# A change to a kernel

A Trainium2 kernel in raw Bass. Each change is traced through the code before it is run; then its result is given, and at the end why.

## The inputs

From the reference program:

~~~python
kernel_name = 'mk_gnn_preln_d4_gnn_r32_ae6f91'
~~~

The reference program's inputs, by name, type and shape:

~~~text
x: float32 [96, 1024]
src: int32 [1536]
dst: int32 [1536]
edge_type_5: int32 [1536]
edge_weight: float32 [1536]
L0_gnn_edge_type_weights: float32 [4]
L0_gnn_wq: float32 [1024, 1024]
L0_gnn_bq: float32 [1024]
L0_gnn_wk: float32 [1024, 1024]
L0_gnn_bk: float32 [1024]
L0_gnn_wv: float32 [1024, 1024]
L0_gnn_bv: float32 [1024]
L0_gnn_wiq: float32 [1024, 1024]
L0_gnn_biq: float32 [1024]
L0_gnn_wik: float32 [1024, 1024]
L0_gnn_bik: float32 [1024]
L0_gnn_wiv: float32 [1024, 1024]
L0_gnn_biv: float32 [1024]
L0_gnn_wo: float32 [1024, 1024]
L0_gnn_bo: float32 [1024]
L1_gnn_bias: float32 [1024]
L2_gnn_W: float32 [1024, 1024]
L2_gnn_b: float32 [1024]
L3_gnn_W1: float32 [1024, 256]
L3_gnn_b1: float32 [256]
L3_gnn_W2: float32 [256, 1024]
L3_gnn_b2: float32 [1024]
~~~

## The kernel

This version passes the check below.

~~~python
from contextlib import ExitStack
import concourse.bass as bass
from concourse import mybir
N = 96
D = 1024
H = 16
DH = D // H
MID = 256
E = 1536
P = 128
KT = D // P
EC = E // P
HALF = 512
ETYPES = 4
EPS = 1e-5
SCALE = DH ** -0.5
NEG = 1.0e30
TPC = 2
CW = TPC * D
STORED = ["q", "k", "v", "iq", "ik", "iv", "o", "W"]
STATIONARY = ["q", "k", "iq", "ik", "v", "iv"]
SPLIT = ["o", "W"]
CPL = KT // TPC
NCHUNK = len(STORED) * CPL + 2
def chunks_of(name):
    return [(name, i) for i in range(CPL)]
WHOLE = [c for name in STATIONARY for c in chunks_of(name)]
PARTED = [c for name in SPLIT for c in chunks_of(name)] + [("W1", 0), ("W2", 0)]
LOADS = WHOLE + PARTED
RAW_RING = 6
SPLIT_RING = 5
IN_FLIGHT = 3
WARM_UP = 12
KEEP_BUSY = (5, 4)
ROWS = N + 1
def gnn_kernel(nc, x, weights, bias_t, bias_rows, b1_row, edge_cols, edge_w, edge_rows, type_w, out):
    f32, f32r, bf16, i32 = (mybir.dt.float32, mybir.dt.float32r, mybir.dt.bfloat16, mybir.dt.int32)
    ALU = mybir.AluOpType
    ACT = mybir.ActivationFunctionType
    AX = mybir.AxisListType
    ctx = ExitStack()
    with ctx:
        def sb(name, shape, dt=f32):
            return ctx.enter_context(nc.sbuf_tensor(name, shape, dt))
        def sem(name):
            return ctx.enter_context(nc.semaphore(name))
        raw = sb("raw", [P, RAW_RING, CW])
        w_hi = sb("w_hi", [P, SPLIT_RING, CW], f32r)
        w_lo = sb("w_lo", [P, SPLIT_RING, CW], f32r)
        set_a, set_b = ((sb(f"{n}_hi", [P, KT, N], f32r), sb(f"{n}_lo", [P, KT, N], f32r))
                        for n in ("set_a", "set_b"))
        parts_of = {"attn": set_b, "ah2": set_a, "ah3": set_b, "ag": set_a}
        h_t = sb("h_t", [P, KT, N])
        q_t = sb("q_t", [P, KT, N])
        k_t = sb("k_t", [P, KT, N])
        xa = sb("xa", [ROWS, D])
        x_hi = sb("x_hi", [ROWS, D], f32r)
        x_lo = sb("x_lo", [ROWS, D], f32r)
        u = sb("u", [N, D])
        arena = sb("arena", [P, 4096])
        dst_oh = sb("dst_oh", [P, EC, 2, N], bf16)
        src_w = sb("src_w", [P, EC, 3, N], bf16)
        src_oh = arena[:, 0:EC * N // 2].bitcast(bf16).rearrange("p (c n) -> p c n", c=EC)
        probs = arena[0:N, 0:1536].rearrange("p (h m) -> p h m", h=H)
        q2t = arena[:, 1536:2304].rearrange("p (k n) -> p k n", k=KT)
        k2t = arena[:, 2304:3072].rearrange("p (k n) -> p k n", k=KT)
        probs_t = arena[0:N, 1536:3072].rearrange("p (h m) -> p h m", h=H)
        v2 = arena[0:N, 3072:4096]
        erow_i = arena[0:2, 1024:1024 + E].bitcast(i32)
        pick_x = sb("pick_x", [ROWS, N], f32r)
        pick_b = sb("pick_b", [DH + 1, 2, N], f32r)
        b_rows = xa[0:DH + 1, :]
        b_parts = sb("b_parts", [DH + 1, D], f32r)
        thirds = sb("thirds", [N, DH + 1])
        sum_r = sb("sum_r", [DH + 1, N], f32r)
        bt = sb("bt", [P, 6, KT])
        b1 = sb("b1", [1, MID])
        ecol_i = sb("ecol_i", [P, 3, EC], i32)
        ecol = sb("ecol", [P, 3, EC])
        ew = sb("ew", [P, EC])
        ew_parts = sb("ew_parts", [P, 3, EC], bf16)
        ew_rest = sb("ew_rest", [P, 2, EC])
        erow = arena[0:2, 3328:3328 + E // 2].bitcast(bf16)
        coef = sb("coef", [2, P], bf16)
        cell = sb("cell", [P, EC])
        later = sb("later", [P, P], bf16)
        junk = arena[:, 2560:2560 + E // 2].bitcast(bf16)
        n_later = sb("n_later", [P, EC])
        digit = sb("digit", [P, EC])
        tw = sb("tw", [P, ETYPES])
        spa = sb("spa", [P, ETYPES])
        spb = sb("spb", [P, ETYPES])
        sp = sb("sp", [P, ETYPES])
        code = sb("code", [P, EC])
        vtmp = sb("vtmp", [P, EC])
        vtmp2 = sb("vtmp2", [P, EC])
        iota_i = arena[:, 640:640 + N].bitcast(i32)
        iota = sb("iota", [P, N])
        ident = sb("ident", [P, P])
        ones = sb("ones", [P, N])
        eps_t = sb("eps_t", [P, 1])
        table = sb("table", [P, 1])
        stats = sb("stats", [N, 4, 4, 6])
        mv = sb("mv", [N, 4, 2])
        std = sb("std", [N, 4])
        rstd = sb("rstd", [N, 4])
        cnt = sb("cnt", [N, 2, N])
        deg = sb("deg", [N, 2])
        dsq = sb("dsq", [N, 2])
        dinv = sb("dinv", [N, 2])
        half_a = sb("half_a", [N, 2, N])
        a2t = sb("a2t", [N, N])
        a3t = sb("a3t", [N, N])
        a_s = sb("a_s", [N, N])
        w96t = sb("w96t", [N, N])
        mask = sb("mask", [N, N])
        cls = sb("cls", [N, N])
        cls_i = sb("cls_i", [N, N], i32)
        mtmp = sb("mtmp", [N, N])
        nmx = sb("nmx", [N, H])
        sm = sb("sm", [N, H])
        rs = sb("rs", [N, H])
        minus_mean = sm[:, 0:4]
        u1t = sb("u1t", [N, N])
        hid = u[:, 0:MID]
        ps = ctx.enter_context(nc.psum_tensor("ps", [P, 8, HALF], f32))
        def place(h):
            return 4 * (2 * (h // 8) + h % 2) + h % 8 // 2
        def v2_ps(b):
            return ps[0:N, 4 + b, MID:HALF]
        def v2_heads(b):
            return v2[:, b * MID:(b + 1) * MID]
        def yt_ps(i, b):
            return ps[:, 2 * i + b, 0:4 * N].rearrange("p (k n) -> p k n", k=4)
        PARTS = [(0, MID, MID + HALF), (1, MID + HALF, D), (2, 0, MID)]
        SL = [slice(a, b) for _, a, b in PARTS]
        def part_of(kt):
            return next(i for i, (_, a, b) in enumerate(PARTS) if a <= kt * P < b)
        def part_ps(i):
            bank, a, b = PARTS[i]
            return ps[0:N, bank, 0:b - a]
        raw_in = [sem(f"raw_in{i}") for i in range(RAW_RING)]
        hi_done = sem("hi_done")
        lo_done = sem("lo_done")
        whole_used = sem("whole_used")
        parted_used = sem("parted_used")
        consts = sem("consts")
        S = {}
        def ev(name):
            if name not in S:
                S[name] = sem(name)
            return S[name]
        y_slot = {"q": 0, "k": 1, "iq": 0, "ik": 1, "v": 0, "iv": 1}
        block = ctx.enter_context(nc.Block())
        def raw_slot(c):
            return LOADS.index(c) % RAW_RING
        def wait_raw(eng, c):
            eng.wait_ge(raw_in[raw_slot(c)], 16 * (LOADS.index(c) // RAW_RING + 1))
        def split_index(c):
            return PARTED.index(c)
        def released(c):
            name, i = c
            if i == CPL - 1:
                return ev({"o": "o_part"}[name]), {"o": 3}[name]
            return parted_used, sum(1 for n, j in PARTED[:split_index(c) + 1] if j < CPL - 1)
        def stored(c):
            name, i = c
            return NCHUNK - 2 + ["W1", "W2"].index(name) if name in ("W1", "W2") else STORED.index(name) * CPL + i
        def columns(tile):
            return slice(0, CW) if tile is None else slice(tile * D, (tile + 1) * D)
        bias_of = {"q": 0, "k": 1, "v": 2, "iq": 3, "ik": 4, "iv": 5}
        NCONST = 5 + EC
        @block.sync
        def _(sp_):
            sp_.dma_start(xa[0:N, :], x).then_inc(ev("x_in"), 16)
            for n, c in enumerate(LOADS):
                if n >= RAW_RING:
                    old = LOADS[n - RAW_RING]
                    if old in WHOLE:
                        sp_.wait_ge(whole_used, WHOLE.index(old) + 1)
                    else:
                        sp_.wait_ge(lo_done, TPC * (split_index(old) + 1))
                if IN_FLIGHT <= n < len(WHOLE):
                    wait_raw(sp_, LOADS[n - IN_FLIGHT])
                sp_.dma_start(raw[:, raw_slot(c), :], weights[stored(c)]).then_inc(raw_in[raw_slot(c)], 16)
                if c == ("iq", 1):
                    sp_.wait_ge(ev("x_parts"), 1)
                    for r in (0, 32):
                        sp_.dma_start(b_rows[r:r + 4, :], bias_rows).then_inc(ev("b_in"), 16)
                    sp_.dma_start(b_rows[DH:DH + 1, :], bias_rows[2:3, :]).then_inc(ev("b_in"), 16)
            sp_.wait_ge(ev("result"), 2)
            sp_.dma_start(out[:, MID:D], xa[0:N, MID:D]).then_inc(ev("stored0"), 16)
            sp_.wait_ge(ev("stored0"), 16)
        @block.gpsimd
        def _(pool):
            pool.iota(iota_i, pattern=[[1, N]], base=0, channel_multiplier=0).then_inc(consts, 1)
            pool.memset(ident[:], 0.0).then_inc(consts, 1)
            pool.memset(later[:], 1.0).then_inc(consts, 1)
            pool.wait_ge(consts, 3)
            pool.affine_select(out=ident[:], in_=ident[:], compare_op=ALU.not_equal, fill=1.0, base=0,
                               pattern=[[-1, P]], channel_multiplier=1).then_inc(consts, 1)
            pool.affine_select(out=later[:], in_=later[:], compare_op=ALU.is_gt, fill=0.0, base=0,
                               pattern=[[1, P]], channel_multiplier=-1).then_inc(consts, 1)
            for c in range(EC):
                pool.memset(digit[:, c:c + 1], 16.0 ** c).then_inc(consts, 1)
            pool.wait_ge(ev("ecol_f"), 1)
            step = ev("code_step")
            steps = [0]
            def chained(ins):
                steps[0] += 1
                ins.then_inc(step, 1)
                pool.wait_ge(step, steps[0])
            for t in range(ETYPES + 1):
                k = (t - 1) % ETYPES
                dst = code if t == 0 else vtmp
                chained(pool.tensor_scalar(dst[:], ecol[:, 2, :], float(t), 2.0 ** k, ALU.is_equal, ALU.mult))
                if t:
                    chained(pool.tensor_tensor(code[:], code[:], vtmp[:], ALU.add))
            pool.wait_ge(consts, NCONST)
            chained(pool.tensor_tensor(code[:], code[:], digit[:], ALU.mult))
            pool.wait_ge(ev("ew_in"), 16)
            chained(pool.tensor_copy(ew_parts[:, 0, :], ew[:]))
            chained(pool.tensor_tensor(ew_rest[:, 0, :], ew[:], ew_parts[:, 0, :], ALU.subtract))
            chained(pool.tensor_copy(ew_parts[:, 1, :], ew_rest[:, 0, :]))
            chained(pool.tensor_tensor(ew_rest[:, 1, :], ew_rest[:, 0, :], ew_parts[:, 1, :], ALU.subtract))
            chained(pool.tensor_copy(ew_parts[:, 2, :], ew_rest[:, 1, :]))
            pool.wait_ge(ev("onehots"), 2)
            for i in range(3):
                pool.tensor_tensor(src_w[:, :, i, :], src_oh,
                                   ew_parts[:, i, :].unsqueeze(2).broadcast_to((P, EC, N)),
                                   ALU.mult).then_inc(ev("edge_rows"), 1)
            pool.wait_ge(ev("last"), 1)
            chained(pool.tensor_tensor(code[:], code[:], n_later[:], ALU.mult))
            pool.tensor_tensor(dst_oh[:, :, 1, :], dst_oh[:, :, 0, :],
                               code[:].unsqueeze(2).broadcast_to((P, EC, N)), ALU.mult).then_inc(ev("edge_rows"), 1)
            pool.wait_ge(ev("present"), 1)
            pool.wait_ge(ev("classes"), 1)
            chained(pool.tensor_copy(cls[:], cls_i[:]))
            chained(pool.tensor_scalar(mask[:], mask[:], 1.0, NEG, ALU.subtract, ALU.mult))
            pool.wait_ge(ev("softplus"), 1)
            for j in range(ETYPES):
                k = (j + 1) % ETYPES
                chained(pool.tensor_scalar(mtmp[:], cls[:], float(j), sp[0:N, k:k + 1], ALU.is_equal, ALU.mult))
                last = pool.tensor_tensor(mask[:], mask[:], mtmp[:], ALU.add)
                if j < ETYPES - 1:
                    chained(last)
            last.then_inc(ev("mask"), 1)
            for b in range(4):
                pool.wait_ge(ev("row_sum"), b + 1)
                pool.tensor_tensor(probs[:, 4 * b:4 * b + 4, :], probs[:, 4 * b:4 * b + 4, :],
                                   rs[:, 4 * b:4 * b + 4].unsqueeze(2).broadcast_to((N, 4, N)),
                                   ALU.mult).then_inc(ev("normalized"), 1)
        @block.scalar
        def _(act):
            act.wait_ge(ev("eps"), 1)
            act.activation(table[:], eps_t[:], ACT.Sqrt).then_inc(ev("tables"), 1)
            act.dma_start(ecol_i[:], edge_cols).then_inc(ev("ecol_in"), 16)
            act.dma_start(erow_i, edge_rows).then_inc(ev("row_in"), 16)
            act.dma_start(tw[:], type_w).then_inc(ev("tw_in"), 16)
            act.dma_start(ew[:], edge_w).then_inc(ev("ew_in"), 16)
            act.dma_start(xa[N:ROWS, :], bias_rows[0:1, :]).then_inc(ev("rows_in"), 16)
            act.dma_start(bt[:], bias_t).then_inc(ev("bt_in"), 16)
            act.dma_start(b1[:], b1_row).then_inc(ev("b1_in"), 16)
            def split(c, tile=None):
                i = split_index(c)
                wait_raw(act, c)
                if i >= SPLIT_RING:
                    used, count = released(PARTED[i - SPLIT_RING])
                    act.wait_ge(used, count)
                s = columns(tile)
                act.activation(w_hi[:, i % SPLIT_RING, s], raw[:, raw_slot(c), s], ACT.Copy)\
                   .then_inc(hi_done, TPC if tile is None else 1)
            def leading_ps(name, tiles, per):
                for b in range(tiles // per):
                    act.wait_ge(ev(f"{name}_mm"), b + 1)
                    act.activation(parts_of[name][0][:, per * b:per * (b + 1), :],
                                   ps[:, 4 + b, 0:per * N].rearrange("p (k n) -> p k n", k=per),
                                   ACT.Copy).then_inc(ev(f"{name}_h"), 1)
            def root(i):
                act.wait_ge(ev(f"mv{i}"), 1)
                act.activation(std[:, i:i + 1], mv[:, i, 1:2], ACT.Sqrt, bias=eps_t[0:N, :]).then_inc(ev(f"std{i}"), 1)
            def centred_part(i, key):
                act.activation(minus_mean[:, i:i + 1], mv[:, i, 0:1], ACT.Copy, scale=-1.0).then_inc(ev(f"minus{i}"), 1)
                act.wait_ge(ev(f"minus{i}"), 1)
                act.activation(u[:, SL[0]], part_ps(0), ACT.Relu, bias=minus_mean[:, i:i + 1]).then_inc(ev(f"u0_{key}"), 1)
            root(0)
            act.wait_ge(ev("row_in"), 16)
            act.activation(erow, erow_i, ACT.Copy).then_inc(ev("erow"), 1)
            act.wait_ge(ev("tr_h"), 2)
            act.wait_ge(ev("h_t"), 1)
            act.activation(h_t[:, 4:8, :], ps[:, 3, 0:4 * N].rearrange("p (k n) -> p k n", k=4),
                           ACT.Copy).then_inc(ev("h_t"), 1)
            act.wait_ge(ev("neg_abs"), 1)
            act.activation(spb[:], spa[:], ACT.Exp).then_inc(ev("sp_exp"), 1)
            act.wait_ge(ev("sp_exp"), 1)
            act.activation(sp[:], spb[:], ACT.Ln, bias=1.0).then_inc(ev("sp_ln"), 1)
            act.wait_ge(ev("x_in"), 16)
            act.wait_ge(ev("rows_in"), 16)
            act.activation(x_hi[:], xa[:], ACT.Copy).then_inc(ev("x_hi"), 1)
            act.wait_ge(ev("deg"), 2)
            act.activation(dsq[:], deg[:], ACT.Sqrt).then_inc(ev("dsq"), 1)
            act.wait_ge(ev("dsq"), 1)
            act.activation(table[:], eps_t[:], ACT.Exp).then_inc(ev("tables"), 1)
            act.wait_ge(ev("b_in"), 48)
            act.activation(b_parts[:], b_rows, ACT.Copy).then_inc(ev("b_hi"), 1)
            for b in range(4):
                act.wait_ge(ev("row_max"), b + 1)
                for k in range(4):
                    h = 4 * b + k
                    last = act.activation(probs[:, h, :], probs[:, h, :], ACT.Exp, bias=nmx[:, h:h + 1], scale=-1.0,
                                          accum_out=sm[:, h:h + 1])
                last.then_inc(ev("exps"), 1)
            split(("o", 0))
            split(("o", 1))
            for b in range(4):
                act.wait_ge(ev("probs_tr"), b + 1)
                act.activation(probs_t[:, 4 * b:4 * b + 4, :],
                               ps[0:N, 4 + b, 0:4 * N].rearrange("p (h m) -> p h m", h=4),
                               ACT.Copy).then_inc(ev("probs_t"), 1)
            split(("o", 2))
            for b in (0, 2):
                act.wait_ge(ev("v2_tr"), b + 1)
                act.activation(v2_heads(b), v2_ps(b), ACT.Copy).then_inc(ev(f"v2_{b}"), 1)
            leading_ps("attn", KT, 2)
            split(("o", 3))
            split(("W", 0))
            split(("W", 1))
            act.wait_ge(ev("tables"), 2)
            act.activation(table[:], eps_t[:], ACT.Sqrt).then_inc(ev("tables"), 1)
            split(("W", 2))
            root(1)
            act.wait_ge(ev("w96_mm"), 1)
            act.activation(w96t[:], ps[0:N, 5, 0:N], ACT.Copy).then_inc(ev("w96t"), 1)
            act.wait_ge(ev("tr_u1"), 1)
            act.activation(u1t[:], ps[0:N, 4, 0:N], ACT.Copy).then_inc(ev("u1t"), 1)
            root(2)
            centred_part(2, "ah2")
            leading_ps("ah2", KT, 2)
            split(("W", 3))
            split(("W1", 0))
            split(("W2", 0))
            root(3)
            centred_part(3, "ah3")
            leading_ps("ah3", KT, 2)
            act.wait_ge(ev("hid_mm"), 1)
            for k in range(2):
                s = slice(k * P, (k + 1) * P)
                act.activation(hid[:, s], ps[0:N, 3, s], ACT.Relu).then_inc(ev("hid"), 1)
            leading_ps("ag", 2, 1)
            act.wait_ge(ev("result"), 3)
            act.dma_start(out[:, 0:MID], xa[0:N, 0:MID]).then_inc(ev("stored1"), 16)
            act.wait_ge(ev("stored1"), 16)
        @block.vector
        def _(dve):
            done = sem("dve_chain")
            chain = [0]
            def link(ins):
                chain[0] += 1
                ins.then_inc(done, 1)
                dve.wait_ge(done, chain[0])
            def split(c, tile=None):
                i = split_index(c)
                dve.wait_ge(hi_done, TPC * i + (TPC if tile is None else tile + 1))
                s = columns(tile)
                dve.tensor_tensor(w_lo[:, i % SPLIT_RING, s], raw[:, raw_slot(c), s],
                                  w_hi[:, i % SPLIT_RING, s].bitcast(f32), ALU.subtract)\
                   .then_inc(lo_done, TPC if tile is None else 1)
            def add_bias(name, dst, blocks=(0, 1)):
                for b in blocks:
                    if b == 0:
                        dve.wait_ge(ev(f"{name}_low"), 1)
                    else:
                        dve.wait_ge(whole_used, CPL * (STATIONARY.index(name) + 1))
                    dve.tensor_tensor(dst[:, 4 * b:4 * b + 4, :], yt_ps(y_slot[name], b),
                                      bt[:, bias_of[name], 4 * b:4 * b + 4].unsqueeze(2).broadcast_to((P, 4, N)),
                                      ALU.add).then_inc(ev(f"{name}_t"), 1)
            def rest_ps(name, tiles, per):
                for b in range(tiles // per):
                    s = slice(per * b, per * (b + 1))
                    hi, lo = parts_of[name]
                    dve.wait_ge(ev(f"{name}_h"), b + 1)
                    dve.tensor_tensor(lo[:, s, :], ps[:, 4 + b, 0:per * N].rearrange("p (k n) -> p k n", k=per),
                                      hi[:, s, :].bitcast(f32), ALU.subtract).then_inc(ev(f"{name}_l"), 1)
            def bn(i, seg, xt):
                return dve.bn_stats(stats[:, i, seg, :], xt)
            def aggregate(i, nseg):
                dve.bn_aggr(mv[:, i, :], stats[:, i, 0:nseg, :]).then_inc(ev(f"mv{i}"), 1)
            def reciprocal_std(i):
                dve.wait_ge(ev(f"std{i}"), 1)
                link(dve.reciprocal(rstd[:, i:i + 1], std[:, i:i + 1]))
            dve.memset(eps_t[:], EPS).then_inc(ev("eps"), 1)
            dve.memset(ones[:], 1.0).then_inc(ev("ones"), 1)
            link(dve.memset(thirds[:], 0.0))
            link(dve.memset(thirds[:, 2:DH:32], 1.0))
            dve.memset(thirds[:, DH:DH + 1], 1.0).then_inc(ev("thirds"), 1)
            link(dve.memset(coef[:], 1.0))
            dve.memset(coef[0:1, :], float(N)).then_inc(ev("coef"), 1)
            dve.wait_ge(ev("x_in"), 16)
            link(bn(0, 0, xa[0:N, 0:HALF]))
            link(bn(0, 1, xa[0:N, HALF:D]))
            aggregate(0, 2)
            dve.wait_ge(consts, 1)
            link(dve.tensor_copy(iota[:], iota_i))
            dve.wait_ge(ev("mv0"), 1)
            for hf in range(2):
                s = slice(hf * HALF, (hf + 1) * HALF)
                if hf:
                    reciprocal_std(0)
                    dve.wait_ge(consts, 5)
                    dve.tensor_scalar(a_s[:], ident[0:N, 0:N], rstd[:, 0:1], None, ALU.mult).then_inc(ev("scale0"), 1)
                dve.tensor_scalar(u[:, s], xa[0:N, s], mv[:, 0, 0:1], 0.0, ALU.subtract, ALU.max).then_inc(ev("h0"), 1)
            def one_hots(oh, k):
                dve.tensor_tensor(oh, iota[:].unsqueeze(1).broadcast_to((P, EC, N)),
                                  ecol[:, k, :].unsqueeze(2).broadcast_to((P, EC, N)),
                                  ALU.is_equal).then_inc(ev("onehots"), 1)
            dve.wait_ge(ev("tr_h"), 1)
            dve.tensor_copy(h_t[:, 0:4, :], ps[:, 2, 0:4 * N].rearrange("p (k n) -> p k n", k=4)).then_inc(ev("h_t"), 1)
            dve.wait_ge(ev("ecol_in"), 16)
            dve.tensor_copy(ecol[:], ecol_i[:]).then_inc(ev("ecol_f"), 1)
            dve.wait_ge(ev("ecol_f"), 1)
            dve.wait_ge(ev("erow"), 1)
            one_hots(src_oh, 0)
            one_hots(dst_oh[:, :, 0, :], 1)
            dve.wait_ge(ev("tw_in"), 16)
            link(dve.tensor_scalar(spa[:], tw[:], -1.0, None, ALU.mult))
            dve.tensor_tensor(spa[:], spa[:], tw[:], ALU.min).then_inc(ev("neg_abs"), 1)
            link(dve.tensor_scalar(vtmp2[:], ecol[:, 0, :], float(N), None, ALU.mult))
            link(dve.tensor_tensor(cell[:], vtmp2[:], ecol[:, 1, :], ALU.add))
            dve.wait_ge(ev("cells"), 1)
            dve.wait_ge(consts, NCONST)
            cells_ps = ps[:, 5:8, :].rearrange("p b n -> p (b n)")
            for c in range(EC):
                s = slice(P * c, P * c + P)
                dve.scalar_tensor_tensor(out=junk[:, s], in0=cells_ps[:, s], scalar=cell[:, c:c + 1], in1=later[:],
                                         op0=ALU.is_equal, op1=ALU.mult, accum_out=n_later[:, c:c + 1])\
                   .then_inc(ev("counted"), 1)
            dve.wait_ge(ev("counted"), EC)
            dve.tensor_scalar(n_later[:], n_later[:], 0.0, None, ALU.is_equal).then_inc(ev("last"), 1)
            dve.wait_ge(ev("sp_ln"), 1)
            link(dve.tensor_scalar(spa[:], tw[:], 0.0, None, ALU.max))
            dve.tensor_tensor(sp[:], sp[:], spa[:], ALU.add).then_inc(ev("softplus"), 1)
            dve.wait_ge(ev("bt_in"), 16)
            add_bias("q", q_t)
            dve.wait_ge(ev("x_hi"), 1)
            dve.tensor_tensor(x_lo[:], xa[:], x_hi[:].bitcast(f32), ALU.subtract).then_inc(ev("x_parts"), 1)
            dve.tensor_tensor(pick_x[:], ident[0:ROWS, 0:N], ident[0:ROWS, N:N + 1].broadcast_to((ROWS, N)),
                              ALU.add).then_inc(ev("x_parts"), 1)
            for i, r in ((0, 1), (1, 3)):
                dve.tensor_tensor(pick_b[:, i, :], ident[0:DH + 1, r:r + 1].broadcast_to((DH + 1, N)),
                                  ident[0:DH + 1, 32 + r:33 + r].broadcast_to((DH + 1, N)),
                                  ALU.add).then_inc(ev("x_parts"), 1)
            add_bias("k", k_t)
            dve.wait_ge(ev("graph_mm"), 1)
            dve.tensor_tensor(cnt[:, 0, :], ps[0:N, 5, 0:N], ident[0:N, 0:N], ALU.add).then_inc(ev("cnt0"), 1)
            link(dve.scalar_tensor_tensor(out=cls[:], in0=ident[0:N, 0:N], scalar=0.5, in1=ps[0:N, 5, N:2 * N],
                                          op0=ALU.mult, op1=ALU.max))
            dve.tensor_scalar(mask[:], cls[:], 0.0, None, ALU.is_gt).then_inc(ev("present"), 1)
            dve.tensor_scalar(cls_i[:], cls[:].bitcast(i32), 23, 3, ALU.logical_shift_right, ALU.bitwise_and)\
               .then_inc(ev("classes"), 1)
            dve.wait_ge(ev("cnt0"), 1)
            dve.tensor_reduce(deg[:, 0:1], cnt[:, 0, :], AX.X, ALU.add).then_inc(ev("deg"), 1)
            dve.wait_ge(ev("cnt_tr"), 1)
            link(dve.tensor_copy(cnt[:, 1, :], ps[0:N, 5, 2 * N:3 * N]))
            dve.tensor_reduce(deg[:, 1:2], cnt[:, 1, :], AX.X, ALU.add).then_inc(ev("deg"), 1)
            dve.wait_ge(ev("dsq"), 1)
            link(dve.reciprocal(dinv[:], dsq[:]))
            for i in range(2):
                dve.tensor_scalar(half_a[:, i, :], cnt[:, i, :], dinv[:, i:i + 1], None,
                                  ALU.mult).then_inc(ev("half_a"), 1)
            add_bias("iq", q2t)
            dve.wait_ge(ev("b_hi"), 1)
            dve.tensor_tensor(b_parts[32:36, :], b_rows[32:36, :], b_parts[32:36, :].bitcast(f32),
                              ALU.subtract).then_inc(ev("b_lo"), 1)
            dve.wait_ge(ev("half_tr"), 2)
            dve.tensor_scalar(a2t[:], ps[0:N, 7, 0:N], dinv[:, 0:1], None, ALU.mult).then_inc(ev("adjacency"), 1)
            dve.tensor_scalar(a3t[:], ps[0:N, 7, N:2 * N], dinv[:, 1:2], None, ALU.mult).then_inc(ev("adjacency"), 1)
            add_bias("ik", k2t)
            dve.wait_ge(ev("row_mm"), 1)
            link(dve.tensor_copy(sum_r[:], ps[0:DH + 1, 2, 0:N]))
            dve.tensor_tensor(sum_r[DH:DH + 1, :], ps[DH:DH + 1, 2, 0:N], sum_r[DH:DH + 1, :].bitcast(f32),
                              ALU.subtract).then_inc(ev("a2_sum"), 1)
            dve.wait_ge(ev("mask"), 1)
            def row_maximum(b):
                s = slice(4 * b, 4 * b + 4)
                dve.wait_ge(ev("scores"), b + 1)
                link(dve.scalar_tensor_tensor(out=probs[:, s, :],
                                              in0=ps[0:N, 4 + b, 0:4 * N].rearrange("p (h m) -> p h m", h=4),
                                              scalar=-SCALE, in1=mask[:].unsqueeze(1).broadcast_to((N, 4, N)),
                                              op0=ALU.mult, op1=ALU.subtract))
                dve.tensor_reduce(nmx[:, s], probs[:, s, :], AX.X, ALU.min).then_inc(ev("row_max"), 1)
            def reciprocal_sum(b):
                s = slice(4 * b, 4 * b + 4)
                dve.wait_ge(ev("exps"), b + 1)
                dve.reciprocal(rs[:, s], sm[:, s]).then_inc(ev("row_sum"), 1)
            for b in range(4):
                row_maximum(b)
            for b in range(4):
                reciprocal_sum(b)
            add_bias("v", k_t)
            for i in range(2):
                split(("o", i))
            add_bias("iv", q_t)
            for b in (1, 3):
                dve.wait_ge(ev("v2_tr"), b + 1)
                dve.tensor_copy(v2_heads(b), v2_ps(b)).then_inc(ev(f"v2_{b}"), 1)
            rest_ps("attn", KT, 2)
            split(("o", 2))
            split(("o", 3))
            split(("W", 0))
            for i in range(3):
                dve.wait_ge(ev("o_part"), i + 1)
                bn(1, i, part_ps(i)).then_inc(ev("stats1"), 1)
            dve.wait_ge(ev("stats1"), 3)
            aggregate(1, 3)
            dve.wait_ge(ev("mv1"), 1)
            dve.tensor_scalar(u[:, 0:N], part_ps(2)[:, 0:N], mv[:, 1, 0:1], 0.0, ALU.subtract, ALU.max)\
               .then_inc(ev("u1"), 1)
            reciprocal_std(1)
            dve.tensor_scalar(a_s[:], ident[0:N, 0:N], rstd[:, 1:2], None, ALU.mult).then_inc(ev("as_l1"), 1)
            dve.wait_ge(ev("l1b_mm"), 1)
            bn(2, 0, part_ps(0))
            dve.wait_ge(ev("l1b_mm"), 2)
            bn(2, 1, part_ps(1))
            dve.wait_ge(ev("x2"), 1)
            link(bn(2, 2, part_ps(2)))
            def norm_and_scale(i, at, key):
                aggregate(i, 3)
                dve.wait_ge(ev(f"mv{i}"), 1)
                for part in (2, 1):
                    dve.tensor_scalar(u[:, SL[part]], part_ps(part), mv[:, i, 0:1], 0.0, ALU.subtract, ALU.max)\
                       .then_inc(ev(f"u{part}_{key}"), 1)
                    if part == 2:
                        reciprocal_std(i)
                        dve.tensor_scalar(a_s[:], at[:], rstd[:, i:i + 1], None, ALU.mult).then_inc(ev(f"as_{key}"), 1)
            norm_and_scale(2, a2t, "ah2")
            rest_ps("ah2", KT, 2)
            for c in (("W", 1), ("W", 2), ("W", 3), ("W1", 0)):
                split(c)
            for i in range(3):
                dve.wait_ge(ev("W_part"), i + 1)
                link(bn(3, i, part_ps(i)))
            norm_and_scale(3, a3t, "ah3")
            rest_ps("ah3", KT, 2)
            split(("W2", 0))
            rest_ps("ag", 2, 1)
            for i in range(3):
                dve.wait_ge(ev("W2_part"), i + 1)
                dve.tensor_copy(xa[0:N, SL[i]], part_ps(i)).then_inc(ev("result"), 1)
        @block.tensor
        def _(pe):
            def mm(o, l, r, start, stop, shared=False):
                return pe.matmul(o, l, r, start=start, stop=stop, skip_group_check=shared)
            def wait_split(c, tile):
                pe.wait_ge(lo_done, TPC * split_index(c) + tile + 1)
            def operands(c, z):
                i = split_index(c)
                hi = w_hi[:, i % SPLIT_RING, :].rearrange("p (t n) -> p t n", t=TPC)
                lo = w_lo[:, i % SPLIT_RING, :].rearrange("p (t n) -> p t n", t=TPC)
                zh, zl = parts_of[z]
                return [(zh, hi), (zh, lo), (zl, hi)]
            def weights_stay(name, ci, z):
                c = (name, ci)
                wait_raw(pe, c)
                w = raw[:, raw_slot(c), :].rearrange("p (t n) -> p t n", t=TPC)
                def columns_of(ot, t):
                    kt = TPC * ci + t
                    for half in range(2):
                        r = slice(DH * half, DH * half + DH)
                        o = ot * P + DH * half
                        last = mm(ps[r, 2 * y_slot[name] + ot // 4, ot % 4 * N:ot % 4 * N + N], w[:, t, o:o + DH],
                                  z[:, kt, :], kt == 0 and ot % 4 == 0, kt == KT - 1, shared=True)
                    return last
                if ci < CPL - 1:
                    for t in range(TPC):
                        for ot in range(KT):
                            last = columns_of(ot, t)
                else:
                    for ot in range(KT):
                        for t in range(TPC):
                            last = columns_of(ot, t)
                        if ot == KT // 2 - 1:
                            last.then_inc(ev(f"{name}_low"), 1)
                last.then_inc(whole_used, 1)
            def chunk(c, z, outs):
                pairs = operands(c, z)
                for t in range(TPC):
                    wait_split(c, t)
                    kt = TPC * c[1] + t
                    for pi, (zp, w) in enumerate(pairs):
                        for acc, a, b in outs:
                            last = mm(acc, zp[:, kt, :], w[:, t, a:b], False, False, shared=True)
                last.then_inc(parted_used, 1)
            def last_chunks(chunks, z, outs, part_done):
                for oi, (acc, a, b) in enumerate(outs):
                    for c in chunks:
                        pairs = operands(c, z)
                        for t in range(TPC):
                            if oi == 0:
                                wait_split(c, t)
                            kt = TPC * c[1] + t
                            for pi, (zp, w) in enumerate(pairs):
                                stop = c == chunks[-1] and t == TPC - 1 and pi == len(pairs) - 1
                                last = mm(acc, zp[:, kt, :], w[:, t, a:b], False, stop, shared=True)
                        if oi == len(outs) - 1 and c != chunks[-1]:
                            last.then_inc(parted_used, 1)
                    last.then_inc(part_done, 1)
            def keep_busy(n):
                for _ in range(n):
                    mm(ps[:, 6, 0:P], ident[:], ident[:], True, True)
            def pair_of_halves(bank, k, rows, kt):
                for half in range(2):
                    r = slice(DH * half, DH * half + DH)
                    c0 = kt * P + DH * half
                    last = mm(ps[r, bank, k * N:(k + 1) * N], rows[:, c0:c0 + DH], a_s[:], True, True)
                return last
            pe.wait_ge(consts, 5)
            keep_busy(WARM_UP)
            pe.wait_ge(ev("scale0"), 1)
            for b in range(2):
                pe.wait_ge(ev("h0"), b + 1)
                for k in range(4):
                    kt = 4 * b + k
                    last = pair_of_halves(2 + b, k, u, kt)
                last.then_inc(ev("tr_h"), 1)
            pe.wait_ge(ev("h_t"), 1)
            weights_stay("q", 0, h_t)
            pe.wait_ge(ev("coef"), 1)
            pe.wait_ge(ev("erow"), 1)
            for b in range(3):
                last = mm(ps[:, 5 + b, :], coef[:], erow[:, b * HALF:(b + 1) * HALF], True, True)
            last.then_inc(ev("cells"), 1)
            weights_stay("q", 1, h_t)
            pe.wait_ge(ev("h_t"), 2)
            for ci in range(2, CPL):
                weights_stay("q", ci, h_t)
            for ci in range(CPL):
                weights_stay("k", ci, h_t)
            pe.wait_ge(ev("counted"), EC)
            pe.wait_ge(ev("edge_rows"), 4)
            for c in range(EC):
                last = mm(ps[0:N, 5, 0:2 * N], src_oh[:, c, :], dst_oh[:, c, :, :].rearrange("p a n -> p (a n)"),
                          c == 0, c == EC - 1)
            last.then_inc(ev("graph_mm"), 1)
            pe.wait_ge(ev("q_t"), 2)
            weights_stay("iq", 0, q_t)
            pe.wait_ge(ev("present"), 1)
            pe.transpose(ps[0:N, 5, 2 * N:3 * N], cnt[:, 0, :], ident[0:N, 0:N]).then_inc(ev("cnt_tr"), 1)
            for ci in range(1, CPL):
                weights_stay("iq", ci, q_t)
            pe.wait_ge(ev("k_t"), 2)
            for ci in range(2):
                weights_stay("ik", ci, k_t)
            pe.wait_ge(ev("half_a"), 2)
            for i in range(2):
                pe.transpose(ps[0:N, 7, i * N:(i + 1) * N], half_a[:, i, :], ident[0:N, 0:N]).then_inc(ev("half_tr"), 1)
            for ci in range(2, CPL):
                weights_stay("ik", ci, k_t)
            pe.wait_ge(ev("iq_t"), 2)
            weights_stay("v", 0, h_t)
            pe.wait_ge(ev("adjacency"), 2)
            pe.wait_ge(ev("ik_t"), 2)
            pe.wait_ge(ev("thirds"), 1)
            mm(ps[0:DH + 1, 2, 0:N], thirds[:], a2t[:], True, True).then_inc(ev("row_mm"), 1)
            for pair in range(2):
                for k in range(4):
                    for odd in range(2):
                        kt = 4 * pair + k
                        r = slice(DH * odd, DH * odd + DH)
                        last = mm(ps[0:N, 4 + 2 * pair + odd, k * N:(k + 1) * N], q2t[r, kt, :], k2t[r, kt, :], True, True)
                        if k == 3:
                            last.then_inc(ev("scores"), 1)
            for ci in range(1, CPL):
                weights_stay("v", ci, h_t)
            def transpose_probs(banks):
                for b in banks:
                    pe.wait_ge(ev("normalized"), b + 1)
                    for k in range(4):
                        last = pe.transpose(ps[0:N, 4 + b, k * N:(k + 1) * N], probs[:, 4 * b + k, :], ident[0:N, 0:N])
                    last.then_inc(ev("probs_tr"), 1)
            def attention(blocks):
                for b in blocks:
                    pe.wait_ge(ev(f"v2_{b}"), 1)
                    for k in range(4):
                        h = 4 * b + k
                        r = slice(DH * (h % 2), DH * (h % 2) + DH)
                        c0 = (k // 2) * N
                        last = mm(ps[r, 4 + b, c0:c0 + N], v2[:, h * DH:(h + 1) * DH], probs_t[:, place(h), :], True, True)
                    last.then_inc(ev("attn_mm"), 1)
            pe.wait_ge(ev("v_t"), 1)
            pe.wait_ge(ev("a2_sum"), 1)
            for ci in range(2):
                weights_stay("iv", ci, k_t)
            transpose_probs(range(4))
            pe.wait_ge(ev("v_t"), 2)
            for ci in range(2, CPL):
                weights_stay("iv", ci, k_t)
            def transpose_v2(blocks):
                pe.wait_ge(ev("probs_t"), 4)
                for b in blocks:
                    pe.wait_ge(ev("iv_t"), b // 2 + 1)
                    for k in range(2):
                        last = pe.transpose(v2_ps(b)[:, k * P:(k + 1) * P], q_t[:, 2 * b + k, :], ident[:])
                    last.then_inc(ev("v2_tr"), 1)
            def into_parts(rows, of, parts, start=False):
                for i in parts:
                    _, c0, c1 = PARTS[i]
                    last = mm(part_ps(i), rows, of[:, c0:c1], start, False, shared=True)
                return last
            def residual_layer(name, z, blocks, part_done):
                outs = [(part_ps(i), a, b) for i, (_, a, b) in enumerate(PARTS)]
                for ci in range(CPL - 2):
                    pe.wait_ge(blocks, ci + 1)
                    chunk((name, ci), z, outs)
                pe.wait_ge(blocks, CPL)
                last_chunks([(name, 2), (name, 3)], z, outs, part_done)
            pe.wait_ge(ev("x_parts"), 4)
            into_parts(pick_x[:], x_hi, range(2), start=True)
            transpose_v2(range(2))
            into_parts(pick_x[:], x_lo, range(2))
            into_parts(pick_x[:], x_hi, (2,), start=True)
            into_parts(pick_x[:], x_lo, (2,))
            transpose_v2(range(2, 4))
            attention(range(4))
            residual_layer("o", "attn", ev("attn_l"), ev("o_part"))
            def edge_weights(chunks):
                for c in chunks:
                    for i in range(3):
                        last = mm(ps[0:N, 5, 0:N], dst_oh[:, c, 0, :], src_w[:, c, i, :],
                                  c == 0 and i == 0, c == EC - 1 and i == 2)
                return last
            pe.wait_ge(ev("b_lo"), 1)
            pe.wait_ge(ev("stats1"), 1)
            into_parts(pick_b[:, 0, :], b_parts, (0,)).then_inc(ev("l1b_mm"), 1)
            edge_weights(range(EC)).then_inc(ev("w96_mm"), 1)
            pe.wait_ge(ev("as_l1"), 1)
            mm(ps[0:N, 4, 0:N], u[:, 0:N], a_s[:], True, True).then_inc(ev("tr_u1"), 1)
            into_parts(pick_b[:, 0, :], b_parts, (1,)).then_inc(ev("l1b_mm"), 1)
            into_parts(pick_b[:, 0, :], b_parts, (2,))
            pe.wait_ge(ev("u1t"), 1)
            pe.wait_ge(ev("w96t"), 1)
            mm(part_ps(2)[:, 0:N], u1t[:], w96t[:], False, False, shared=True).then_inc(ev("x2"), 1)
            keep_busy(KEEP_BUSY[0])
            def aggregation(key):
                pe.wait_ge(ev(f"as_{key}"), 1)
                for b in range(4):
                    for k in range(2):
                        kt = 2 * b + k
                        pe.wait_ge(ev(f"u{part_of(kt)}_{key}"), 1)
                        last = pair_of_halves(4 + b, k, u, kt)
                    last.then_inc(ev(f"{key}_mm"), 1)
            aggregation("ah2")
            into_parts(sum_r[:], b_parts, range(3))
            residual_layer("W", "ah2", ev("ah2_l"), ev("W_part"))
            pe.wait_ge(ev("b1_in"), 16)
            mm(ps[0:N, 3, 0:MID], ones[0:1, :], b1[:], True, False)
            keep_busy(KEEP_BUSY[1])
            aggregation("ah3")
            i = split_index(("W1", 0))
            hi_z, lo_z = parts_of["ah3"]
            for kt in range(KT):
                if kt % 4 == 0:
                    wait_split(("W1", 0), kt // 4)
                if kt % 2 == 0:
                    pe.wait_ge(ev("ah3_l"), kt // 2 + 1)
                s = slice(kt * MID, (kt + 1) * MID)
                hi, lo = w_hi[:, i % SPLIT_RING, s], w_lo[:, i % SPLIT_RING, s]
                mm(ps[0:N, 3, 0:MID], hi_z[:, kt, :], hi, False, False)
                mm(ps[0:N, 3, 0:MID], hi_z[:, kt, :], lo, False, False)
                last = mm(ps[0:N, 3, 0:MID], lo_z[:, kt, :], hi, False, kt == KT - 1)
            last.then_inc(ev("hid_mm"), 1)
            into_parts(pick_b[:, 1, :], b_parts, range(3))
            for k in range(2):
                pe.wait_ge(ev("hid"), k + 1)
                mm(ps[:, 4 + k, 0:N], hid[:, k * P:(k + 1) * P], a3t[:], True, True).then_inc(ev("ag_mm"), 1)
            for t in range(TPC):
                wait_split(("W2", 0), t)
            (zh, hi), (_, lo), (zl, _) = operands(("W2", 0), "ag")
            for n, (_, a, b) in enumerate(PARTS):
                for t in range(TPC):
                    pe.wait_ge(ev("ag_h"), t + 1)
                    for w in (hi, lo):
                        mm(part_ps(n), zh[:, t, :], w[:, t, a:b], False, False, shared=True)
                for t in range(TPC):
                    pe.wait_ge(ev("ag_l"), t + 1)
                    last = mm(part_ps(n), zl[:, t, :], hi[:, t, a:b], False, t == TPC - 1, shared=True)
                last.then_inc(ev("W2_part"), 1)
def kernel(**inputs):
    import numpy as np
    import concourse.bacc as bacc
    from concourse.bass_utils import run_bass_kernel_spmd
    a = {k: np.asarray(v) for k, v in inputs.items()}
    def chunks(w_kn):
        k, n = w_kn.shape
        return w_kn.reshape(k // (TPC * P), TPC, P, n).transpose(0, 2, 1, 3).reshape(-1, P, TPC * n)
    full = ["L0_gnn_wq", "L0_gnn_wk", "L0_gnn_wv", "L0_gnn_wiq", "L0_gnn_wik", "L0_gnn_wiv", "L0_gnn_wo", "L2_gnn_W"]
    w1 = a["L3_gnn_W1"].reshape(KT, P, MID).transpose(1, 0, 2).reshape(1, P, CW)
    weights = np.ascontiguousarray(np.concatenate([chunks(a[n].T) for n in full] + [w1, chunks(a["L3_gnn_W2"])]))
    cols = ["L0_gnn_bq", "L0_gnn_bk", "L0_gnn_bv", "L0_gnn_biq", "L0_gnn_bik", "L0_gnn_biv"]
    bias_t = np.ascontiguousarray(np.stack([a[n].reshape(KT, P).T for n in cols], axis=1))
    bias_rows = np.stack([a[n] for n in ("L0_gnn_bo", "L1_gnn_bias", "L2_gnn_b", "L3_gnn_b2")])
    edge_cols = np.ascontiguousarray(np.stack([a[n].reshape(EC, P).T for n in ("src", "dst", "edge_type_5")], axis=1))
    arrays = {
        "x": a["x"], "weights": weights, "bias_t": bias_t, "bias_rows": bias_rows,
        "b1_row": a["L3_gnn_b1"].reshape(1, MID), "edge_cols": edge_cols,
        "edge_w": np.ascontiguousarray(a["edge_weight"].reshape(EC, P).T),
        "edge_rows": np.ascontiguousarray(np.stack([a["src"], a["dst"]])),
        "type_w": np.ascontiguousarray(np.broadcast_to(a["L0_gnn_edge_type_weights"], (P, ETYPES))),
    }
    nc = bacc.Bacc("TRN2", target_bir_lowering=False, num_devices=1)
    aps = [nc.dram_tensor(n, v.shape, mybir.dt.from_np(v.dtype), kind="ExternalInput").ap() for n, v in arrays.items()]
    out = nc.dram_tensor("out", (N, D), mybir.dt.float32, kind="ExternalOutput").ap()
    gnn_kernel(nc, *aps, out)
    r = run_bass_kernel_spmd(nc, [arrays], core_ids=[0])
    return r.results[0]["out"]
~~~

## The check

Each version is built for the chip and then run in the instruction-level simulator with its race detector on. The run must end, and the outputs must be finite and agree with the reference within bounds. A version can fail by a data race, a semaphore race, a deadlock, NaN or inf, wrong values, a read of memory that it has not written, or a refusal by the build. The simulator fills memory that was never written with NaN and refuses most reads of bytes that still belong to an earlier tile.

## Change 1, to the kernel above

~~~diff
--- before.py
+++ after.py
@@ -30,7 +30,7 @@
 RAW_RING = 6
 SPLIT_RING = 5
 IN_FLIGHT = 3
-WARM_UP = 12
+WARM_UP = 10
 KEEP_BUSY = (5, 4)
 ROWS = N + 1
 def gnn_kernel(nc, x, weights, bias_t, bias_rows, b1_row, edge_cols, edge_w, edge_rows, type_w, out):
@@ -314,6 +314,8 @@
             split(("o", 1))
             for b in range(4):
                 act.wait_ge(ev("probs_tr"), b + 1)
+                if b == 3:
+                    act.wait_ge(ev("a2_sum"), 1)
                 act.activation(probs_t[:, 4 * b:4 * b + 4, :],
                                ps[0:N, 4 + b, 0:4 * N].rearrange("p (h m) -> p h m", h=4),
                                ACT.Copy).then_inc(ev("probs_t"), 1)
@@ -459,6 +461,7 @@
                .then_inc(ev("classes"), 1)
             dve.wait_ge(ev("cnt0"), 1)
             dve.tensor_reduce(deg[:, 0:1], cnt[:, 0, :], AX.X, ALU.add).then_inc(ev("deg"), 1)
+            add_bias("iq", q2t)
             dve.wait_ge(ev("cnt_tr"), 1)
             link(dve.tensor_copy(cnt[:, 1, :], ps[0:N, 5, 2 * N:3 * N]))
             dve.tensor_reduce(deg[:, 1:2], cnt[:, 1, :], AX.X, ALU.add).then_inc(ev("deg"), 1)
@@ -467,18 +470,13 @@
             for i in range(2):
                 dve.tensor_scalar(half_a[:, i, :], cnt[:, i, :], dinv[:, i:i + 1], None,
                                   ALU.mult).then_inc(ev("half_a"), 1)
-            add_bias("iq", q2t)
             dve.wait_ge(ev("b_hi"), 1)
             dve.tensor_tensor(b_parts[32:36, :], b_rows[32:36, :], b_parts[32:36, :].bitcast(f32),
                               ALU.subtract).then_inc(ev("b_lo"), 1)
+            add_bias("ik", k2t)
             dve.wait_ge(ev("half_tr"), 2)
-            dve.tensor_scalar(a2t[:], ps[0:N, 7, 0:N], dinv[:, 0:1], None, ALU.mult).then_inc(ev("adjacency"), 1)
-            dve.tensor_scalar(a3t[:], ps[0:N, 7, N:2 * N], dinv[:, 1:2], None, ALU.mult).then_inc(ev("adjacency"), 1)
-            add_bias("ik", k2t)
-            dve.wait_ge(ev("row_mm"), 1)
-            link(dve.tensor_copy(sum_r[:], ps[0:DH + 1, 2, 0:N]))
-            dve.tensor_tensor(sum_r[DH:DH + 1, :], ps[DH:DH + 1, 2, 0:N], sum_r[DH:DH + 1, :].bitcast(f32),
-                              ALU.subtract).then_inc(ev("a2_sum"), 1)
+            dve.tensor_scalar(a2t[:], ps[0:N, 3, 0:N], dinv[:, 0:1], None, ALU.mult).then_inc(ev("adjacency"), 1)
+            dve.tensor_scalar(a3t[:], ps[0:N, 3, N:2 * N], dinv[:, 1:2], None, ALU.mult).then_inc(ev("adjacency"), 1)
             dve.wait_ge(ev("mask"), 1)
             def row_maximum(b):
                 s = slice(4 * b, 4 * b + 4)
@@ -497,6 +495,10 @@
             for b in range(4):
                 reciprocal_sum(b)
             add_bias("v", k_t)
+            dve.wait_ge(ev("probs_tr"), 4)
+            link(dve.tensor_copy(sum_r[:], ps[0:DH + 1, 7, 4 * N:5 * N]))
+            dve.tensor_tensor(sum_r[DH:DH + 1, :], ps[DH:DH + 1, 7, 4 * N:5 * N], sum_r[DH:DH + 1, :].bitcast(f32),
+                              ALU.subtract).then_inc(ev("a2_sum"), 1)
             for i in range(2):
                 split(("o", i))
             add_bias("iv", q_t)
@@ -534,8 +536,11 @@
                         dve.tensor_scalar(a_s[:], at[:], rstd[:, i:i + 1], None, ALU.mult).then_inc(ev(f"as_{key}"), 1)
             norm_and_scale(2, a2t, "ah2")
             rest_ps("ah2", KT, 2)
-            for c in (("W", 1), ("W", 2), ("W", 3), ("W1", 0)):
-                split(c)
+            for i in (1, 2):
+                split(("W", i))
+            for t in range(TPC):
+                split(("W", 3), t)
+            split(("W1", 0))
             for i in range(3):
                 dve.wait_ge(ev("W_part"), i + 1)
                 link(bn(3, i, part_ps(i)))
@@ -643,24 +648,21 @@
             last.then_inc(ev("graph_mm"), 1)
             pe.wait_ge(ev("q_t"), 2)
             weights_stay("iq", 0, q_t)
-            pe.wait_ge(ev("present"), 1)
-            pe.transpose(ps[0:N, 5, 2 * N:3 * N], cnt[:, 0, :], ident[0:N, 0:N]).then_inc(ev("cnt_tr"), 1)
             for ci in range(1, CPL):
                 weights_stay("iq", ci, q_t)
             pe.wait_ge(ev("k_t"), 2)
             for ci in range(2):
                 weights_stay("ik", ci, k_t)
-            pe.wait_ge(ev("half_a"), 2)
-            for i in range(2):
-                pe.transpose(ps[0:N, 7, i * N:(i + 1) * N], half_a[:, i, :], ident[0:N, 0:N]).then_inc(ev("half_tr"), 1)
+            pe.wait_ge(ev("present"), 1)
+            pe.transpose(ps[0:N, 5, 2 * N:3 * N], cnt[:, 0, :], ident[0:N, 0:N]).then_inc(ev("cnt_tr"), 1)
             for ci in range(2, CPL):
                 weights_stay("ik", ci, k_t)
             pe.wait_ge(ev("iq_t"), 2)
             weights_stay("v", 0, h_t)
-            pe.wait_ge(ev("adjacency"), 2)
+            pe.wait_ge(ev("half_a"), 2)
             pe.wait_ge(ev("ik_t"), 2)
-            pe.wait_ge(ev("thirds"), 1)
-            mm(ps[0:DH + 1, 2, 0:N], thirds[:], a2t[:], True, True).then_inc(ev("row_mm"), 1)
+            for i in range(2):
+                pe.transpose(ps[0:N, 3, i * N:(i + 1) * N], half_a[:, i, :], ident[0:N, 0:N]).then_inc(ev("half_tr"), 1)
             for pair in range(2):
                 for k in range(4):
                     for odd in range(2):
@@ -687,10 +689,13 @@
                         last = mm(ps[r, 4 + b, c0:c0 + N], v2[:, h * DH:(h + 1) * DH], probs_t[:, place(h), :], True, True)
                     last.then_inc(ev("attn_mm"), 1)
             pe.wait_ge(ev("v_t"), 1)
-            pe.wait_ge(ev("a2_sum"), 1)
+            pe.wait_ge(ev("adjacency"), 2)
             for ci in range(2):
                 weights_stay("iv", ci, k_t)
-            transpose_probs(range(4))
+            transpose_probs(range(3))
+            pe.wait_ge(ev("thirds"), 1)
+            mm(ps[0:DH + 1, 7, 4 * N:5 * N], thirds[:], a2t[:], True, True)
+            transpose_probs((3,))
             pe.wait_ge(ev("v_t"), 2)
             for ci in range(2, CPL):
                 weights_stay("iv", ci, k_t)
@@ -714,12 +719,10 @@
                 pe.wait_ge(blocks, CPL)
                 last_chunks([(name, 2), (name, 3)], z, outs, part_done)
             pe.wait_ge(ev("x_parts"), 4)
-            into_parts(pick_x[:], x_hi, range(2), start=True)
-            transpose_v2(range(2))
-            into_parts(pick_x[:], x_lo, range(2))
-            into_parts(pick_x[:], x_hi, (2,), start=True)
-            into_parts(pick_x[:], x_lo, (2,))
-            transpose_v2(range(2, 4))
+            into_parts(pick_x[:], x_hi, range(3), start=True)
+            into_parts(pick_x[:], x_lo, range(3))
+            pe.wait_ge(ev("a2_sum"), 1)
+            transpose_v2(range(4))
             attention(range(4))
             residual_layer("o", "attn", ev("attn_l"), ev("o_part"))
             def edge_weights(chunks):
@@ -748,8 +751,10 @@
                         pe.wait_ge(ev(f"u{part_of(kt)}_{key}"), 1)
                         last = pair_of_halves(4 + b, k, u, kt)
                     last.then_inc(ev(f"{key}_mm"), 1)
+            pe.wait_ge(ev("u2_ah2"), 1)
+            into_parts(sum_r[:], b_parts, (2,))
             aggregation("ah2")
-            into_parts(sum_r[:], b_parts, range(3))
+            into_parts(sum_r[:], b_parts, range(2))
             residual_layer("W", "ah2", ev("ah2_l"), ev("W_part"))
             pe.wait_ge(ev("b1_in"), 16)
             mm(ps[0:N, 3, 0:MID], ones[0:1, :], b1[:], True, False)
~~~

### Trace

1. The diff, hunk by hunk.
- `WARM_UP` 12 to 10: fewer idle matmuls into bank 6.
- Scalar: `a2_sum` is awaited before the fourth `probs_t` copy (bank 7).
- Vector: `add_bias("iq", q2t)` moves ahead of the `cnt_tr` wait.
- Vector: `add_bias("ik", k2t)` moves ahead of the `half_tr` wait; a2t/a3t are read from bank 3 instead of 7; the `row_mm` block goes.
- Vector: `sum_r` is built after `add_bias("v")`, from bank 7 columns 384:480, behind `probs_tr` 4.
- Vector: `split(("W", 3), t)` goes per tile.
- Tensor: the cnt transpose moves into `ik`; the half transposes move after `v` 0, into bank 3; the thirds product moves between `transpose_probs` blocks, into bank 7.
- Tensor: the iv phase waits on `adjacency` where it waited on `a2_sum`.
- Tensor: the pick_x products run over `range(3)` before any `transpose_v2`, then `a2_sum`, then all four v2 blocks.
- Tensor: `sum_r` for part 2 precedes `aggregation("ah2")`.

2. Warm-up. `keep_busy(WARM_UP)` writes bank 6 before `cells`, with start and stop both set each time. Ten trips leave the same state as twelve.

3. The iq and ik moves: is there a cycle? The tensor queue runs iq 0 to 3 after `q_t` 2, waits `k_t` 2, runs ik 0 and 1, waits `present`, then transposes cnt. The vector queue has passed `add_bias("k")`, `present` and deg 0 when it waits for `iq_low`, which needs nothing later from it. Then `cnt_tr` comes, deg reaches 2, scalar gives `dsq`, and vector gives `half_a` 2. The `b_hi` wait needs `b_in` 48, which needs `x_parts` 1, already given. `add_bias("ik")` needs ik 3, which the tensor queue issues before its `half_a` wait. No cycle forms. The arena: q2t (1536:2304) overlaps erow_i, read by scalar before `erow`, on which vector waited; k2t (2304:3072) overlaps junk, written by vector itself and closed by `counted` 12.

4. Half transposes in bank 3. Bank 3 held ik's upper block. The tensor queue has `pe.wait_ge(ev("ik_t"), 2)` before them, so both ik reads are finished. Vector reads bank 3 after `half_tr` 2. The next writer of bank 3 is iv, behind `pe.wait_ge(ev("adjacency"), 2)`. Between them the tensor queue touches only banks 4 to 7 (scores) and 0, 1 (v). Bank 5, last read through the `cnt_tr` copy, is closed for scores by `half_a` 2. Closed.

5. Thirds product in bank 7. Columns 4N:5N are 384:480, inside 512; the output has 65 partitions. Did vector finish reading the fourth scores block there? `transpose_probs(range(3))` waits `normalized` 3, hence `row_sum` 3, and every `reciprocal_sum` follows all four `row_maximum` calls, whose bank reads are closed by `link`. a2t is closed by `adjacency` 2 and thirds by its own wait. The product's start flag clears status bits only; the four transposes that follow accumulate nothing. The Trainium skill's TensorE page states that matmuls complete in program order, so `probs_tr` 4 covers the product as well.

6. Readers of bank 7 then: vector reads sum_r after `probs_tr` 4, and scalar holds its bank 7 copy until `a2_sum`. The PSUM page treats two engines reading one bank and quadrant together as a collision; the scalar wait separates them. Could it deadlock? Vector reaches `a2_sum` after `add_bias("v")`, needing only the tensor queue through `transpose_probs((3,))`, which needs `normalized` 4, `v_t` 1 and iv 0, 1. None depends on scalar's fourth copy. Closed. The later v2 transpose into bank 7 columns 256:512 overlaps 384:480 but sits behind `a2_sum` and `probs_t` 4.

7. The pick_x hunk. Which banks do the three parts occupy? `PARTS = [(0, MID, MID + HALF), (1, MID + HALF, D), (2, 0, MID)]`: part 0 is bank 0 with 512 columns, part 1 bank 1 with 256, part 2 bank 2 with 256, each on partitions 0:96. Who uses those banks just before? `y_slot["v"]` is 0, banks 0 and 1, whose readers are closed by `pe.wait_ge(ev("v_t"), 2)`. `y_slot["iv"]` is 1, so `yt_ps(1, 0)` is bank 2 columns 0:384 and `yt_ps(1, 1)` is bank 3.

8. Has vector finished reading bank 2 when part 2 is written? The reader is `add_bias("iv", q_t)`: block 0 waits `iv_low` and reads bank 2 columns 0:384, on all 128 partitions, giving `iv_t` 1. In the earlier code the order was parts 0 and 1, `transpose_v2(range(2))` with its `pe.wait_ge(ev("iv_t"), b // 2 + 1)`, and only then part 2; that `iv_t` 1 wait guarded bank 2. Now the tensor queue goes: iv chunk 3, `pe.wait_ge(ev("x_parts"), 4)`, then `into_parts(pick_x[:], x_hi, range(3), start=True)`. `x_parts` reached 4 before `add_bias("k")`, long earlier, so it orders nothing here.

9. Does another wait reach that read transitively? The last waits before the write are `v_t` 2, `normalized` 4, `thirds`, the raw_in semaphores and `x_parts`. `v_t` comes from `add_bias("v")`, which precedes `sum_r`, two `split` calls and `add_bias("iv")` on the vector queue. Raw loads wait on `whole_used` or on `lo_done`, but the iv chunks (loads 20 to 23) wait only on `whole_used` of loads 14 to 17. None follows the iv read. The new `a2_sum` wait comes after the pick_x products, and `a2_sum` itself precedes `add_bias("iv")`, so even that would not cover it.

10. Numbers: `iv_low` fires in iv chunk 3 after ot = 3. The tensor queue then does ot 4 to 7, two x_hi products in banks 0 and 1, and the third in bank 2 columns 0:256, partitions 0:96, overwriting iv tiles 0, 1 and most of 2. Vector may still be in `split(("o", 1))`. Write and read share bytes and have no order: a race, and a possible bank collision. If the write lands first, q_t block 0 is also wrong.

11. Remaining places. Part 2 of sum_r waits `u2_ah2`, the last reader of bank 2 (its bn read is linked earlier); parts 0 and 1 follow `aggregation`, which waits u0 and u1. `split(("W", 3), t)` waits `hi_done` at 2i+1 and 2i+2 and gives `lo_done` one each, total unchanged at two. Both hold.

12. Weighing: the deadlock checks close and the bank 3 and bank 7 reuse is guarded. The bank 2 write lost its `iv_t` wait on every schedule, and a race detector should meet it before output values are compared. The forecast is a data race between the tensor write of part 2 and the vector read in `add_bias("iv")`.

Verdict before the run: it fails with a data race (chance of passing: 3 in 100).

### Result

The version failed with a data race.

~~~text
PsumBankConflict: PSUM bank conflict (core 0): DVE READ(ps) and the earlier PE WRITE(ps) both use PSUM bank 2, partitions 0-31, and nothing orders them: the earlier instruction is PE instruction #851 and engine DVE is only synchronized with PE instructions through #829.
Prior Instruction I-1530 :  PE Matmult out=[dt.float32@ps_set+1024:[[4096, 96], [1, 256]]] in=[dt.float32r@x_lo_set:[[1024, 97], [1, 256]], dt.float32r@pick_x_set:[[96, 97], [1, 96]]] start_tensor_calc=False stop_tensor_calc=False tile_size=(128, 128) tile_position=(0, 0) 
Current Instruction I-524 : DVE TensorTensor wait:S[iv_low]>=1 out=[dt.float32@q_t_set:[[768, 128], [1, 384]]] in=[dt.float32@ps_set+1024:[[4096, 128], [1, 384]], dt.float32@bt_set+40:[[48, 128], [1, 4], [0, 96]]] op=AluOpType.add  update:S[iv_t]++1
~~~

## Trying a fix

Step 8 found this. PE #851 (I-1530) is the `x_lo` product into part 2 at offset 1024, bank 2; DVE I-524, giving `iv_t`, reads there, synchronized only through #829. An `iv_t` 1 wait before both part 2 products restores the lost order.

~~~diff
--- before.py
+++ after.py
@@ -720,4 +720,5 @@
                 last_chunks([(name, 2), (name, 3)], z, outs, part_done)
             pe.wait_ge(ev("x_parts"), 4)
+            pe.wait_ge(ev("iv_t"), 1)
             into_parts(pick_x[:], x_hi, range(3), start=True)
             into_parts(pick_x[:], x_lo, range(3))
~~~

`iv_t` 1 marks the end of the only read of bank 2 by `add_bias("iv")`, so both part 2 products follow it. Vector reaches that read through `a2_sum` and two splits of `o`, which need only `probs_tr` 4 and scalar splits issued earlier, so no cycle forms. Bank 3 remains guarded by `iv_t` 2 before its q_t half is used. The main risk is a second conflict around bank 7 or bank 5 that the first hid; the guards recounted there hold. Chance of passing: 91 in 100.

The patched version passed the check.

The run confirms that the `iv_t` 1 wait orders bank 2 and that no second fault hid behind it, in the simulator only (the patched version was not run on a chip). It cures the fault but adds more order than needed: parts 0 and 1, in banks 0 and 1, now wait too and lose their possible overlap with the iv read. With parts 0 and 1 issued first, the wait could stand just before part 2.

## Why change 1 failed

The rule comes from the Trainium skill's PSUM page: no two engines may use one bank and quadrant together unsynchronized. Before the change, `transpose_v2(range(2))` stood ahead of part 2, and its first `iv_t` wait ordered the read before the write. A chip is exposed too: that page reports an error and wrong data for a collision, and a write landing first would destroy iv sums (not run).

The trace in hindsight. Step 8 decided it. Step 9 ruled out the other waits, and step 10 followed the tensor queue to the overwrite, naming the `x_hi` product; the message reports the `x_lo` product that follows it into the same bank, equally unordered.

Step 9 has a false "only"; its load numbers are right. Loads 20 to 23 reuse the slots of loads 14 to 17, but they also pass `wait_raw` on loads 17 to 20 through `IN_FLIGHT`, so they do not wait only on `whole_used`; the extra waits do not follow the iv read either.

The patched version passed with the hunks of steps 3 to 6 and 11 in place, which settles their doubts together for the simulator; no run tested one of them alone.

To carry over. When an access to a PSUM bank is moved ahead of another block on its engine's queue, check whether a wait inside that block was what ordered another engine's earlier access to the bank before it.
